# A change to a kernel

A Trainium2 kernel in raw Bass. Each change is traced through the code before it is run; then its result is given, and at the end why.

## The inputs

From the reference program:

~~~python
kernel_name = 'mk_prb_d1_jaxref_r4_de8ee5'
~~~

The reference program's inputs, by name, type and shape:

~~~text
L0_attn_X: float32 [8, 512, 256]
L0_attn_Wq: float32 [16, 256, 128]
L0_attn_bq: float32 [16, 128]
L0_attn_Wk: float32 [16, 256, 128]
L0_attn_bk: float32 [16, 128]
L0_attn_Wv: float32 [16, 256, 64]
L0_attn_bv: float32 [16, 64]
L0_attn_Wo: float32 [1024, 256]
L0_attn_bo: float32 [256]
L0_attn_gamma: float32 [256]
L0_attn_beta: float32 [256]
L0_attn_lam: float32 []
L0_ffn_switch_w: float32 [256, 8]
L0_ffn_switch_b: float32 [8]
L0_ffn_w1: float32 [8, 256, 1024]
L0_ffn_b1: float32 [8, 1024]
L0_ffn_w2: float32 [8, 1024, 256]
L0_ffn_b2: float32 [8, 256]
~~~

## The kernel

This version passes the check below. Parts that the changes do not touch are left out, as marked.

~~~python
from contextlib import ExitStack
import concourse.bass as bass
from concourse import mybir
F32 = mybir.dt.float32
F32R = mybir.dt.float32r
I32 = mybir.dt.int32
U32 = mybir.dt.uint32
ALU = mybir.AluOpType
ACT = mybir.ActivationFunctionType
AXX = mybir.AxisListType.X
P, LOG_P = 128, 7
B, S, E = 8, 512, 256
H, D = 16, 64
T = B * S
NT = T // P
KT = E // P
EPS = 1e-5
SCALE = float(D) ** -0.5
OUT_SCALE = 1.0 - 0.8
NE, F = 8, 1024
# ... lines 21 to 26 left out
FS = FFN_TILE // P
PAIRS = H // 2
QT = S // P
TPP = 2 * QT
ITERS = B * PAIRS // 2
WQK = KT * 2 * 2 * P
WPAIR = WQK + KT * 2 * D
C_ID, C_UP, C_T = 0, P, 2 * P
C_TOKEN = C_T + FFN_TILES
CONSTS = C_TOKEN + NT
WHOLE = PAIRS // 2
SC = SLOTS // P
M_HIGH, M_UNIT = P, P + 48
M_PAIR = M_UNIT + NT
MARKS = M_PAIR + NE * PAIR_TILES
def width(n):
    return FS if n < PAIR_TILES else 1
MOMENT_STEPS, RECIPROCAL_STEP = 9, 5
def moments_first(nc, step, stats, mom):
    v = nc.vector
    mean, dif, ve, rec = (mom[:, k, :] for k in (0, 2, 3, 4))
    v.tensor_tensor(mean, stats[:, :, 1], stats[:, :, 4], ALU.add)
    v.tensor_tensor(dif, stats[:, :, 1], stats[:, :, 4], ALU.subtract)
    step(v.tensor_tensor(ve, stats[:, :, 2], stats[:, :, 5], ALU.add))
    v.tensor_scalar(mean, mean, 0.5, None, ALU.mult)
    v.tensor_scalar(dif, dif, 0.5, None, ALU.mult)
    step(v.tensor_scalar(ve, ve, 1.0 / E, EPS, ALU.mult, ALU.add))
    step(v.tensor_tensor(dif, dif, dif, ALU.mult))
    step(v.tensor_tensor(ve, ve, dif, ALU.add))
    step(v.reciprocal(rec, ve))
def moments_second(nc, dve, step, mom, s_root, roots):
    v = nc.vector
    rstd, dif, ve, root = (mom[:, k, :] for k in (1, 2, 3, 5))
    dve.wait_ge(s_root, roots)
    step(v.tensor_tensor(dif, root, root, ALU.mult))
    step(v.tensor_tensor(dif, dif, ve, ALU.mult))
    step(v.tensor_scalar(dif, dif, -0.5, 1.5, ALU.mult, ALU.add))
    step(v.tensor_tensor(rstd, root, dif, ALU.mult))
GROUP = 2 * P
GROUPS = T // GROUP
PER_BATCH = S // GROUP
X_PAIRS, X_STEP = (3, 5), 3
MAGIC, NEWTON = 1597463007.0, 3
WARM = (12, 8)
LATER_STEPS = QT + 7 + 3 * NEWTON
EX = 3
WVC = 2 * P + NE
ROUTE_FROM = 452
ROUTE_OPS = (1,) * 8 + (0, 0, 2, 1) + (2,) * 8 + (1,) * 6 + (2,) * 2 + (1,) * 5
ONE_HOTS_FROM = 480
POOL_HOTS = 20
def front_stage(nc, ins, wp_d, xn_d, oW_d, oP_d, consts, slot_u, prob, tile_expert, token, ahead, s_ost):
    with ExitStack() as ctx:
        def sb(name, shape, dt=F32):
            return ctx.enter_context(nc.sbuf_tensor(name, shape, dt))
        def ps(name, shape):
            return ctx.enter_context(nc.psum_tensor(name, shape, F32))
        def sem(name):
            return ctx.enter_context(nc.semaphore(name))
        def then(first, second):
            with ExitStack() as early:
                was = [early.enter_context(nc.sbuf_tensor(*x)) for x in first]
            return was, [ctx.enter_context(nc.sbuf_tensor(*x)) for x in second]
        tne = [P, NT, NE]
        with ExitStack() as early:
            xl = [early.enter_context(nc.sbuf_tensor(f"xl{b}", [P, KT, S], F32R)) for b in (1, 0)][::-1]
            xn = early.enter_context(nc.sbuf_tensor("xn", [P, 2, S], F32))
        with ExitStack() as early:
            _, exr, oh, inc, exc, ones, col, den, line, column, column_u, high_hot, low_hot, marks, plan = (
                early.enter_context(nc.sbuf_tensor(name, shape, U32 if name == "column_u" else F32))
                for name, shape in (
                    ("xl_last", [P, KT, S]), ("ex_r", tne), ("oh", tne), ("inc", [P, NE, NT]), ("exc", [P, NE, NT]),
                    ("ones", [P, P]), ("col", [P, NT]), ("den", [P, NT]), ("line", [P, NT]), ("column", [P, NT]),
                    ("column_u", [P, NT]), ("high_hot", [P, NT, SC]), ("low_hot", [P, NT, P]),
                    ("marks", [P, MARKS]), ("plan", [P, 14 * NE])))
        sb("x_home", [P, 2, T])
        flat = exr[:, :, :].rearrange("p t e -> p (t e)")
        units_of = flat[:, 0:NE * NT].rearrange("p (e j) -> p e j", j=NT)
        pairs_of = flat[:, 0:NE * PAIR_TILES].rearrange("p (e j) -> p e j", j=PAIR_TILES)
        past = flat[:, 0:FFN_TILES * NE].rearrange("p (n e) -> p n e", e=NE)
        lg = sb("lg", tne)
        xh = [sb(f"xh{b}", [P, KT, S], F32R) for b in range(2)]
        w = [sb(f"w{j}", [P, 2, WQK], F32R) for j in range(2)]
        raw = [sb(f"raw{j}", [P, WQK]) for j in range(2)]
        wv_raw, wv = then([(f"wv_raw{a}", [P, 2, KT, WVC], F32) for a in range(2)],
                          [(f"wv{a}", [P, 2, KT, WVC], F32R) for a in range(2)])
        bias = sb("bias", [P, PAIRS, 4])
        bias_of = {"q": 0, "k": 2}
        bv = sb("bv", [P, PAIRS * P])
        lam = sb("lam", [P, 1])
        parts = {"q": [sb(f"q_parts{u}", [P, 2, S], F32R) for u in range(2)],
                 "k": [sb(f"k_parts{u}", [P, 2, S], F32R) for u in range(2)]}
        qs = [[sb(f"qs{j}{u}", [P, 2, S], F32R) for u in range(2)] for j in range(2)]
        ks = [[sb(f"ks{j}{u}", [P, 2, 2, S], F32R) for u in range(2)] for j in range(2)]
        v = [sb(f"v{a}", [P, QT, 2 * P]) for a in range(2)]
        stats = [sb(f"stats{i}", [P, QT, 6]) for i in range(2)]
        mom = [sb(f"mom{i}", [P, 8, QT]) for i in range(2)]
        ex = sb("e", [P, EX, 2, S])
        pm = sb("pm", [P, 4, S])
        oT = ahead.oT
        oT_whole = oT[:, 0, :, :].bitcast(F32)
        pT = [[sb(f"pT{j}{u}", [P, QT, S]) for u in range(2)] for j in range(2)]
        nmax = sb("nmax", [P, 2, 2])
        rsum, rrec = sb("rsum", [P, 4, 2]), sb("rrec", [P, 4, 2])
        sw, swb, weight = sb("sw", [P, KT, NE]), sb("swb", [P, NE]), sb("weight", [P, NE])
        units, pairs, pair_end, pair_stop, pair_base, less, singles, single_end, limit, single_at, shift = (
            plan[:, k * NE:(k + 1) * NE] for k in range(11))
        te_f = plan[:, 11 * NE:11 * NE + FFN_TILES]
        p_score = [ps(f"p_score{a}", [P, 2, S]) for a in range(2)]
        p_tr, p_pv = ps("p_tr", [P, QT, P]), ps("p_pv", [P, S])
        p_proj = [ps(f"p_proj{a}", [P, S]) for a in range(2)]
        pX = [(p_score[0][:, n, :] if n < PER_BATCH else p_pv[:, :]).rearrange("p (k s) -> p k s", s=GROUP)
              for n in range(PER_BATCH + 1)]
        p_token = p_proj[0][:, 0:SC]
        ahead.p_last = p_pv
        pC, pR = (p_proj[1][:, a * NT * NE:(a + 1) * NT * NE].rearrange("p (t e) -> p t e", e=NE) for a in range(2))
        s_const, s_sw, s_bias = sem("n_const"), sem("n_sw"), sem("n_bias")
        s_x = [sem(f"n_x{n}") for n in range(GROUPS)]
        s_xst, s_stat, s_m, s_root, s_xn = sem("n_xst"), sem("n_stat"), sem("n_mom"), sem("n_root"), sem("n_xn")
        s_xnd, s_later = sem("n_xnd"), sem("n_later")
        s_xtr, s_swhi, s_swlo = sem("n_xtr"), sem("n_swhi"), sem("n_swlo")
        s_raw, s_rawv = [sem(f"w_raw{a}") for a in range(2)], [sem(f"w_rawv{a}") for a in range(2)]
        s_wvhi, s_wvlo = sem("w_vhi"), sem("w_vlo")
        s_wqs = sem("w_qs")
        s_wqhi, s_wqlo, s_wst = sem("w_qhi"), sem("w_qlo"), [sem(f"w_st{j}") for j in range(2)]
        s_ones, s_slots, s_hot, s_table, s_token, s_hot_dve = (sem(f"r_{x}") for x in ("ones", "slots", "hot", "table", "token", "hot_dve"))
        s_marks = sem("r_marks")
        s_lg, s_rd, s_re, s_rank, s_route = sem("r_lg"), sem("r_dve"), sem("r_exp"), sem("r_rank"), sem("r_route")
        s_w, s_wv = [sem(f"a_w{j}") for j in range(2)], [sem(f"a_wv{a}") for a in range(2)]
        s_dup = [[sem(f"a_dup{j}{u}") for u in range(2)] for j in range(2)]
        s_xhi, s_xlo = sem("a_xhi"), sem("a_xlo")
        s_proj, s_hi, s_lo, s_vp, s_v = sem("a_proj"), sem("a_hi"), sem("a_lo"), sem("a_vp"), sem("a_v")
        s_score, s_max, s_exp = sem("a_score"), sem("a_max"), sem("a_exp")
        s_rec, s_e2, s_comb = sem("a_rec"), sem("a_e2"), sem("a_comb")
        s_tr, s_pT, s_pv, s_ohi, s_o = sem("a_tr"), sem("a_pT"), sem("a_pv"), sem("a_ohi"), sem("a_o")
        s_lam, s_bq, s_bv = sem("a_lam"), sem("a_bq"), sem("a_bv")
        ident = consts[:, C_ID:C_ID + P]
        upper = consts[:, C_UP:C_UP + P]
        LAG = 4
        DUPS = 8
        NPAIRS = 2 * ITERS
        STEPS = NPAIRS * TPP
        SHIFTED, ONEHOT = 2, 8
        EXP_STEP, RANK_STEP, ONES_STEP = ROUTE_FROM + 2, ROUTE_FROM + 10, ROUTE_FROM - TPP
        RANK_PAIR = RANK_STEP // TPP
        ORDER = ("q0", "k0", "q1", "k1")
# ... lines 173 to 178 stand in the diff
        def low_hot_of(c):
            return low_hot[:, c, :]
        def batch_of(pair):
            return pair // PAIRS
        def whole(pair):
            return pair % PAIRS < WHOLE
        def parted(pair):
            return pair // PAIRS * (PAIRS - WHOLE) + pair % PAIRS - WHOLE + 1
        def one_hot(engine, c, s_done):
            engine.tensor_scalar(low_hot_of(c), marks[:, 0:P], line[:, c:c + 1], None, ALU.is_equal)
            engine.tensor_scalar(high_hot[:, c, :], marks[:, M_HIGH:M_HIGH + SC], column[:, c:c + 1],
                                 consts[:, C_TOKEN + c:C_TOKEN + c + 1], ALU.is_equal, ALU.mult).then_inc(s_done, 1)
        def weights(j, part, what, u, k):
            o = (0 if what == "q" else KT * 2 * P) + k * 2 * P + u * P
            return w[j][:, part, o:o + P]
        def x_part(batch, part, k, a, b):
            if part == 0:
                return xh[batch % 2][:, k, a:b]
            return xl[batch % 2][:, k, a:b]
        def wv_of(pair, part, of=wv):
            return of[pair // 2 % 2][:, part, :, pair % 2 * P:(pair % 2 + 1) * P]
        def unit_of(pair):
            return (0, 1) if pair == 0 else (pair + 1,) if pair + 1 < NPAIRS else ()
        def with_logits(n):
            return n // 2 % QT == 0
        def v_banks(n):
            own = bank_of(n, "v")
            if n == 0:
                return [(p_tr[:, :, :].rearrange("p k s -> p (k s)"), 0), (p_pv[:, :], 0)]
            return [(own[:, :], 0), (p_pv[:, :], 0)] if with_logits(n) else [(own[:, :], 0), (own[:, :], 2 * P)]
        def raw_x(n):
            a = n % PER_BATCH * GROUP
            return xn[:, :, a:a + GROUP]
        def bank_of_x(n):
            return pX[min(n, PER_BATCH)]
        def group_at(pair):
            if pair % PAIRS in X_PAIRS and batch_of(pair) + 1 < B:
                return PER_BATCH * (batch_of(pair) + 1) + X_PAIRS.index(pair % PAIRS)
            return None
        def normed(n):
            return 2 * n + 2 - PER_BATCH if n >= PER_BATCH else n + 1
        x_v = ins["x"].rearrange("(n s p) e -> n p s e", s=2, p=P)
        xn_v = xn_d.rearrange("(n s p) e -> n p s e", s=2, p=P)
        HALF = KT * 2 * P
        def spread_by(queue, u, what, pair, maps=range(2)):
            j = pair % 2
            src = parts[what][u]
            for m in maps:
# ... lines 227 to 233 stand in the diff
                        queue.dma_start(ks[j][u][half * D:(half + 1) * D, m, :, :].bitcast(F32),
                                        a[:, :, :].bitcast(F32)).then_inc(s_dup[j][u], 16)
        block = ctx.enter_context(nc.Block())
        @block.sync
        def _(sp):
            def load_x(n):
                if n >= PER_BATCH and n % PER_BATCH == 0:
                    sp.wait_ge(s_xst, 16 * n)
                    sp.wait_ge(s_xtr, n)
                sp.dma_start(raw_x(n), x_v[n]).then_inc(s_x[n], 16)
            def load_raw(pair):
                if pair >= 2:
                    sp.wait_ge(s_wqlo, 2 * (pair - 2) + 2)
                sp.dma_start(raw[pair % 2][:, :], ins["w_attn"][pair, :, 0:WQK]).then_inc(s_raw[pair % 2], 16)
            def load_raw_v(pair):
                if pair >= 4:
                    sp.wait_ge(s_vp, 2 * (pair // 2 - 2) + 2)
                    sp.wait_ge(s_wst[pair % 2], 32 * ((pair - 4) // 2 + 1))
                sp.dma_start(wv_of(pair, 1, wv_raw),
                             ins["w_attn"][pair, :, WQK:WPAIR].rearrange("p (k d) -> p k d", d=P)
                             ).then_inc(s_rawv[pair % 2], 16)
            def store_w(pair):
                j = pair % 2
                sp.wait_ge(s_wvlo, pair + 1)
                sp.dma_start(wp_d[pair, :, :, WQK:WPAIR].rearrange("p a (k d) -> p a k d", d=P),
                             wv[pair // 2 % 2][:, :, :, j * P:(j + 1) * P].bitcast(F32)).then_inc(s_wst[j], 16)
                sp.wait_ge(s_wqlo, 2 * pair + 2)
                sp.dma_start(wp_d[pair, :, :, 0:WQK], w[j][:, :, :].bitcast(F32)).then_inc(s_wst[j], 16)
            def load_w(pair):
                j = pair % 2
                sp.wait_ge(s_proj, 4 * (pair - 2) + 4)
                if pair < PAIRS + 2:
                    sp.wait_ge(s_wst[j], 32 * (PAIRS // 2))
                sp.dma_start(w[j][:, :, :].bitcast(F32), wp_d[pair % PAIRS, :, :, 0:WQK]).then_inc(s_w[j], 16)
            def load_wv(it):
                a = it % 2
                sp.wait_ge(s_vp, 2 * (it - 2) + 2)
                for c in range(2):
                    if it < QT + 2:
                        sp.wait_ge(s_wst[c], 32 * (it - 1))
                    sp.dma_start(wv[a][:, :, :, c * P:(c + 1) * P].bitcast(F32),
                                 wp_d[(2 * it + c) % PAIRS, :, :, WQK:WPAIR].rearrange("p a (k d) -> p a k d", d=P)
                                 ).then_inc(s_wv[a], 16)
            def spread(u, what, pair):
                n = 4 * pair + 2 * u + (what == "k")
                sp.wait_ge(s_lo, n + 1)
                spread_by(sp, u, what, pair)
            def store_o(pair):
                batch = batch_of(pair)
                sp.wait_ge(s_o, pair + 1)
                h, a, b = pair % PAIRS, batch * PER_BATCH, (batch + 1) * PER_BATCH
                if whole(pair):
                    sp.dma_start(oW_d[:, a:b, h, :], oT_whole).then_inc(s_ost, 16)
                else:
                    sp.dma_start(oP_d[:, a:b, h - WHOLE, :, :], oT[:, :, :, :].bitcast(F32)).then_inc(s_ost, 16)
            load_x(0)
            load_x(1)
            sp.dma_start(consts[:, :], ins["consts"]).then_inc(s_const, 16)
            load_raw(0)
            sp.dma_start(bias[:, :, :], ins["attn_bias"]).then_inc(s_bias, 16)
            sp.dma_start(lam[:, :], ins["lam"]).then_inc(s_bias, 16)
            load_raw_v(0)
            load_raw(1)
            load_raw_v(1)
# ... lines 298 to 314 left out
            for pair in range(NPAIRS):
                if pair == NPAIRS - PAIRS:
# ... lines 317 to 320 left out
                if pair + 1 < NPAIRS:
# ... lines 322 to 329 left out
                if pair + 1 < NPAIRS:
# ... lines 331 to 335 left out
                if pair + 1 < NPAIRS:
                    spread(1, "k", pair + 1)
                if PAIRS <= pair + 3 < NPAIRS:
# ... lines 339 to 343 left out
            sp.wait_ge(s_proj, 4 * NPAIRS)
            sp.wait_ge(s_vp, NPAIRS)
# ... lines 346 to 351 left out
            store_o(NPAIRS - 2)
        @block.gpsimd
        def _(pool):
# ... lines 355 to 368 left out
            for e in range(NE):
                last_op = nc.gpsimd.memset(weight[:, e:e + 1], float(NE - e))
            last_op.then_inc(s_ones, 1)
# ... lines 372 to 388 left out
                nc.gpsimd.tensor_scalar(e2, e2, rrec[:, g % 4, 1:2], lam[:, 0:1], ALU.mult, ALU.mult).then_inc(s_e2, 1)
                if g == 4:
                    low_v(2)
                if st == 6 and pair + 3 < PAIRS:
                    low_v(pair + 3)
                if pair + 2 < PAIRS:
                    if st == 3:
                        low_qk(pair + 2, 0)
                    if st == 5:
                        low_qk(pair + 2, 1)
                if st == X_STEP and group_at(pair):
                    store_xn(group_at(pair))
                if g == ONES_STEP:
                    pool.wait_ge(s_proj, 4 * (pair + 1))
                    pool.wait_ge(s_xst, 16 * GROUPS)
                    nc.gpsimd.memset(ones[:, :], 1.0).then_inc(s_ones, 1)
                if 0 <= g - ONE_HOTS_FROM < POOL_HOTS:
                    if g == ONE_HOTS_FROM:
                        pool.wait_ge(s_slots, 1)
                        pool.wait_ge(s_marks, 16)
                    one_hot(nc.gpsimd, g - ONE_HOTS_FROM, s_hot)
                if g == STEPS - 4:
                    pool.wait_ge(s_token, 1)
                    pool.wait_ge(s_xst, 16 * GROUPS)
                    ahead.gather(pool, 0, 0)
                if g == STEPS - 3:
                    ahead.gather(pool, 0, 1)
            for s in range(FS):
                ahead.gather(pool, 1, s)
        @block.scalar
        def _(act):
            def high_v(pair):
                act.wait_ge(s_rawv[pair % 2], 16 * (pair // 2 + 1))
                nc.scalar.copy(wv_of(pair, 0), wv_of(pair, 1, wv_raw)).then_inc(s_wvhi, 1)
            def scale_q(pair):
                act.wait_ge(s_raw[pair % 2], 16 * (pair // 2 + 1))
                wq = raw[pair % 2][:, 0:HALF]
                nc.scalar.activation(wq, wq, ACT.Identity, scale=SCALE).then_inc(s_wqs, 1)
            def high_qk(pair, half):
                a, b = half * HALF, (half + 1) * HALF
                if half == 0:
                    act.wait_ge(s_wqs, pair + 1)
                    if pair >= 2:
                        act.wait_ge(s_proj, 4 * (pair - 2) + 4)
                        act.wait_ge(s_wst[pair % 2], 32 * (pair // 2))
                nc.scalar.copy(w[pair % 2][:, 0, a:b], raw[pair % 2][:, a:b]).then_inc(s_wqhi, 1)
            def root():
                act.wait_ge(s_m, RECIPROCAL_STEP)
                nc.scalar.activation(mom[0][:, 5, :], mom[0][:, 4, :], ACT.Sqrt).then_inc(s_root, 1)
            def normalise(n):
                act.wait_ge(s_m, MOMENT_STEPS + 1)
                tile = raw_x(n)[:, 0, :]
                nc.scalar.activation(tile, tile, ACT.Identity, bias=mom[0][:, 6, 2 * n:2 * n + 1],
                                     scale=mom[0][:, 1, 2 * n:2 * n + 1]).then_inc(s_xn, 1)
            def x_high(n):
                batch, c = n // PER_BATCH, n % PER_BATCH * GROUP
                act.wait_ge(s_xtr, n + 1)
                if batch >= 2:
                    act.wait_ge(s_proj, 4 * PAIRS * (batch - 1))
                    act.wait_ge(s_vp, PAIRS * (batch - 1))
                nc.scalar.copy(xh[batch % 2][:, :, c:c + GROUP], bank_of_x(n)).then_inc(s_xhi, 1)
            def high_part(pair, what):
                n = 4 * pair + ORDER.index(what)
                u, j = int(what[1]), pair % 2
                act.wait_ge(s_proj, n + 1)
                if pair >= 1:
                    act.wait_ge(s_dup[1 - j][u], 16 * DUPS * ((pair - 1) // 2 + 1))
                if n == 0:
                    act.wait_ge(s_bq, 1)
                b = bias[:, pair % PAIRS, bias_of[what[0]] + u:bias_of[what[0]] + u + 1]
                nc.scalar.activation(parts[what[0]][u][:, 0, :], bank_of(pair, what)[:, :],
                                     ACT.Identity, bias=b).then_inc(s_hi, 1)
            def copy_pT(g):
                pair, st = g // TPP, g % TPP
                act.wait_ge(s_tr, g + 1)
                if st == 0 and pair >= 2:
                    act.wait_ge(s_pv, pair - 1)
                qt = st % QT
                nc.scalar.copy(pT[pair % 2][st // QT][:, :, qt * P:(qt + 1) * P], p_tr[:, :, :]).then_inc(s_pT, 1)
            def copy_o(pair):
                act.wait_ge(s_pv, pair + 1)
                if pair >= 1:
                    act.wait_ge(s_ost, 16 * pair)
                if whole(pair):
                    nc.scalar.copy(oT_whole, p_pv[:, :].rearrange("p (g s) -> p g s", s=GROUP)).then_inc(s_o, 1)
                else:
                    nc.scalar.copy(oT[:, :, 0, :], p_pv[:, :].rearrange("p (g s) -> p g s", s=GROUP)).then_inc(s_ohi, 1)
            root()
            for n in range(PER_BATCH):
                normalise(n)
            scale_q(0)
            high_qk(0, 0)
            for n in range(PER_BATCH):
                x_high(n)
            high_qk(0, 1)
            high_v(0)
            high_part(0, "q0")
            high_part(0, "k0")
            act.wait_ge(s_lo, 2)
            spread_by(act, 0, "k", 0, (0,))
            act.wait_ge(s_sw, 16)
            nc.scalar.copy(wv[0][:, 0, :, 2 * P:WVC], sw[:, :, :]).then_inc(s_swhi, 1)
            high_part(0, "q1")
            high_part(0, "k1")
            high_v(1)
            scale_q(1)
            high_qk(1, 0)
            high_qk(1, 1)
            for g in range(STEPS):
                pair, st = g // TPP, g % TPP
                if st == 2 and pair >= 2:
                    copy_o(pair - 2)
                what = AT_STEP.get(st - 1)
                if what and pair + 1 < NPAIRS:
                    high_part(pair + 1, what)
                if st == X_STEP + 1 and group_at(pair):
                    x_high(group_at(pair))
                if g >= LAG:
                    copy_pT(g - LAG)
                for m in range(2):
                    act.wait_ge(s_max, g + 1)
                    if m == 0 and g >= EX:
                        act.wait_ge(s_comb, g - EX + 1)
                    nc.scalar.activation(ex[:, g % EX, m, :], p_score[g % 2][:, m, :], ACT.Exp,
                                         bias=nmax[:, g % 2, m:m + 1],
                                         accum_out=rsum[:, g % 4, m:m + 1]).then_inc(s_exp, 1)
                if g == EXP_STEP:
                    act.wait_ge(s_rd, SHIFTED)
                    nc.scalar.activation(exr[:, :, :], lg[:, :, :], ACT.Exp).then_inc(s_re, 1)
                if g == 3:
                    high_v(2)
                if st == 5 and pair + 3 < PAIRS:
                    high_v(pair + 3)
# ... lines 522 to 541 left out
            copy_o(NPAIRS - 2)
# ... lines 543 to 550 left out
        def _(dve):
# ... lines 552 to 631 left out
            def routing():
# ... lines 633 to 669 left out
                for e in range(NE):
                    last_op = vec.tensor_tensor_scan(inc[:, e, :], ones[:, 0:NT], cnt[:, e, :], 0.0,
                                                     ALU.mult, ALU.add)
                step(last_op)
# ... lines 674 to 785 left out
            def add_bv(n):
# ... lines 787 to 790 left out
                rows = bv[:, 2 * P * (it % QT):2 * P * (it % QT + 1)]
                banks = v_banks(n)
                if not with_logits(n):
                    vec.tensor_tensor(v[it % 2][:, 2 * half:2 * half + 2, :],
                                      banks[0][0].rearrange("p (t d) -> p t d", d=2 * P),
                                      rows.unsqueeze(1).to_broadcast([P, 2, 2 * P]), ALU.add).then_inc(s_v, 1)
                    return
                for s, (bank, o) in enumerate(banks):
                    t = n // PAIRS * QT + 2 * half + s
                    vec.tensor_tensor(lg[:, t, :], bank[:, 2 * P:WVC], swb[:, :], ALU.add).then_inc(s_lg, 1)
                    last_op = vec.tensor_tensor(v[it % 2][:, 2 * half + s, :], bank[:, 0:2 * P], rows, ALU.add)
                last_op.then_inc(s_v, 1)
# ... lines 803 to 829 left out
            for g in range(STEPS):
# ... lines 831 to 834 left out
                vec.tensor_reduce(nmax[:, g % 2, :], p_score[g % 2][:, :, :], AXX, ALU.max,
# ... lines 836 to 839 left out
                if what and pair + 1 < NPAIRS:
# ... lines 841 to 846 left out
                if st == V_STEP + 1 and pair + 1 < NPAIRS:
# ... lines 848 to 883 left out
            low_o(NPAIRS - 2)
# ... lines 885 to 889 left out
        def _(pe):
            def transpose_x(n):
# ... lines 892 to 896 left out
                for k in range(KT):
                    for s in range(2):
                        last_op = nc.tensor.transpose(bank_of_x(n)[:, k, s * P:(s + 1) * P],
                                                      raw_x(n)[:, s, k * P:(k + 1) * P], ident)
                last_op.then_inc(s_xtr, 1)
# ... lines 902 to 904 left out
                for _ in range(count):
                    nc.tensor.transpose(p_tr[:, 0, :], ident, ident)
            def ranks():
                pe.wait_ge(s_ones, 2)
                pe.wait_ge(s_lo, 4 * (RANK_PAIR + 1) + 3)
                pe.wait_ge(s_rd, ONEHOT)
                nc.tensor.matmul(pR, upper, oh[:, :, :], start=True, stop=True)
                nc.tensor.matmul(pC, ones[:, :], oh[:, :, :], start=True, stop=True).then_inc(s_rank, 1)
            def project(pair, what):
                n = 4 * pair + ORDER.index(what)
                j, u, batch = pair % 2, int(what[1]), batch_of(pair)
                bank = bank_of(pair, what)
                if what == "q0":
                    if pair >= 1:
                        pe.wait_ge(s_lo, 4 * pair - 1)
                    if pair == RANK_PAIR + 2:
                        pe.wait_ge(s_rd, ONEHOT + 3)
                    if pair < PAIRS:
                        pe.wait_ge(s_wqlo, 2 * pair + 1)
                    else:
                        pe.wait_ge(s_w[j], 16 * ((pair - PAIRS) // 2 + 1))
                    pe.wait_ge(s_xlo, PER_BATCH * (batch + 1))
                elif what == "k0":
                    if pair >= 1:
                        pe.wait_ge(s_lo, 4 * pair)
                    if pair < PAIRS:
                        pe.wait_ge(s_wqlo, 2 * pair + 2)
                elif what == "q1":
                    pe.wait_ge(s_lo, 4 * pair + 2)
                elif pair >= 1:
                    pe.wait_ge(s_v, pair + 1)
                else:
                    pe.wait_ge(s_lo, 1)
                for k in range(KT):
                    for c, (a, b) in enumerate(((0, 0), (0, 1), (1, 0))):
                        last_op = nc.tensor.matmul(bank[:, :], weights(j, a, what[0], u, k), x_part(batch, b, k, 0, S),
                                                   start=(k == 0 and c == 0), stop=(k == KT - 1 and c == 2))
                last_op.then_inc(s_proj, 1)
            def values(n):
                it, half = n // 2, n % 2
                batch, columns = batch_of(2 * it), WVC if with_logits(n) else 2 * P
                if n >= 1:
                    pe.wait_ge(s_lo, 4 * n + 1)
                    pe.wait_ge(s_v, n)
                if with_logits(n) and n >= 3:
                    pe.wait_ge(s_o, n - 2)
                if it < QT:
                    pe.wait_ge(s_wvlo, 2 * it + 2)
                    pe.wait_ge(s_swlo, 1)
                else:
                    pe.wait_ge(s_wv[it % 2], 32 * ((it - QT) // 2 + 1))
                pe.wait_ge(s_xlo, PER_BATCH * (batch + 1))
                for s, (bank, o) in enumerate(v_banks(n)):
                    c = (2 * half + s) * P
                    for k in range(KT):
                        for i, (a, b) in enumerate(((0, 0), (0, 1), (1, 0))):
                            last_op = nc.tensor.matmul(bank[:, o:o + columns], x_part(batch, a, k, c, c + P),
                                                       wv[it % 2][:, b, k, 0:columns],
                                                       start=(k == 0 and i == 0), stop=(k == KT - 1 and i == 2))
                last_op.then_inc(s_vp, 1)
            def scores(g):
                pair, st = g // TPP, g % TPP
                j, u, qt = pair % 2, st // QT, st % QT
                if qt == 0:
# ... lines 969 to 979 stand in the diff
                if g == 0:
                    pe.wait_ge(s_v, 1)
                if g >= 1:
                    pe.wait_ge(s_pT, g)
                for k in range(QT):
                    last_op = nc.tensor.transpose(p_tr[:, k, :], pm[:, g % 4, k * P:(k + 1) * P], ident)
                last_op.then_inc(s_tr, 1)
            def times_v(pair, key_tiles):
                j, it = pair % 2, pair // 2
                if key_tiles[0] == 0:
                    pe.wait_ge(s_pT, (pair + 1) * TPP)
                    pe.wait_ge(s_v, 2 * it + 2)
                    if pair + 2 < NPAIRS and with_logits(pair + 2):
                        pe.wait_ge(s_v, pair + 3)
                    if pair >= 1:
                        pe.wait_ge(s_o, pair)
                    if group_at(pair + 1):
                        pe.wait_ge(s_xlo, group_at(pair + 1) + 1)
                for k in key_tiles:
                    for u in range(2):
                        c = j * P + u * D
                        last_op = nc.tensor.matmul(p_pv[u * D:(u + 1) * D, :], v[it % 2][:, k, c:c + D],
                                                   pT[j][u][:, k, :], start=(k == 0), stop=(k == QT - 1))
                if key_tiles[-1] == QT - 1:
                    last_op.then_inc(ahead.s_last_pv if pair == NPAIRS - 1 else s_pv, 1)
            def find_tokens(quarter):
                if quarter == 0:
                    pe.wait_ge(s_lo, 4 * NPAIRS)
                    pe.wait_ge(s_v, NPAIRS)
                    pe.wait_ge(s_hot, POOL_HOTS)
                    pe.wait_ge(s_hot_dve, NT - POOL_HOTS)
                for c in range(NT // 4 * quarter, NT // 4 * (quarter + 1)):
                    last_op = nc.tensor.matmul(p_token, low_hot_of(c), high_hot[:, c, :],
                                               start=(c == 0), stop=(c == NT - 1))
                if quarter == 3:
                    last_op.then_inc(s_table, 1)
            def first_transposes():
                pe.wait_ge(s_token, 1)
                pe.wait_ge(ahead.landed["xs"][0], 16 * FS)
                for k in range(KT):
                    for s in range(FS):
                        last_op = nc.tensor.transpose(ahead.p_x[0][:, k, s * P:(s + 1) * P],
                                                      ahead.tiles["xs"][0][s][:, k * P:(k + 1) * P], ident)
                last_op.then_inc(ahead.s_tr, 1)
            pe.wait_ge(s_const, 16)
            keep_warm(WARM[0])
            for n in range(PER_BATCH):
                transpose_x(n)
            keep_warm(WARM[1])
            for what in ORDER:
                project(0, what)
            for g in range(STEPS):
                pair, st = g // TPP, g % TPP
                scores(g)
                if g >= LAG:
                    transposes(g - LAG)
                if st == PV_FIRST and 1 <= pair < NPAIRS - 1:
                    times_v(pair - 1, (0, 1))
                if st == PV_LAST and pair >= 2:
                    times_v(pair - 2, (2, 3))
                if pair == NPAIRS - 1 and st in FIND_AT:
                    find_tokens(FIND_AT.index(st))
                if g == RANK_STEP:
                    ranks()
                if st in AT_STEP and pair + 1 < NPAIRS:
# ... lines 1045 to 1047 left out
                if st == V_STEP and pair + 1 < NPAIRS:
# ... lines 1049 to 1052 left out
            times_v(NPAIRS - 2, (0, 1))
            transposes(STEPS - 3)
            times_v(NPAIRS - 2, (2, 3))
# ... lines 1056 to 1058 left out
            times_v(NPAIRS - 1, range(QT))
class Ahead:
    def __init__(self, nc, ins, xn_d, tile_expert, token, oT, warm, sem):
        sems = {k: [sem(f"f_{k}{j}") for j in range(2)] for k in ("xs", "w1", "w2", "b1", "b2")}
        self.oT, self.warm = oT, warm
        self.s_tr, self.s_xhi, self.s_xlo = sem("f_tr"), sem("f_xhi"), sem("f_xlo")
        self.s_w1hi, self.s_w1lo = sem("f_w1hi"), sem("f_w1lo")
        self.s_last_pv, self.s_last_hi, self.s_last_lo = sem("a_last_pv"), sem("a_last_hi"), sem("a_last_lo")
# ... lines 1067 to 1069 left out
        with ExitStack() as early:
            def two(name, shape, dt=F32):
                return [early.enter_context(nc.sbuf_tensor(f"{name}_{j}", shape, dt)) for j in range(2)]
# ... lines 1073 to 1078 left out
        with ExitStack() as early:
            for bank in range(6):
                early.enter_context(nc.psum_tensor(f"bank{bank}", [P, S], F32))
            self.p_x = [early.enter_context(nc.psum_tensor(f"p_x{j}", [P, KT, FFN_TILE], F32)) for j in range(2)]
    def expert(self, sp, n):
        return sp.value_load(self.tile_expert[0:1, bass.ds(n, 1)], min_val=0, max_val=NE - 1)
    def load(self, sp, j, name, e):
        dst, src = self.tiles[name][j], self.ins[name][bass.ds(e, 1)]
        if len(dst.shape) == 3:
            sp.dma_start(dst[:, :, :], src.rearrange("a p k f -> (a p) k f")).then_inc(self.landed[name][j], 16)
        else:
            sp.dma_start(dst[:, :], src.rearrange("a p f -> (a p) f")).then_inc(self.landed[name][j], 16)
# ... lines 1091 to 1096 left out
def ffn_and_output_stage(nc, ins, ys_d, oW_d, oP_d, consts, tile_expert, slot_u, prob, ahead, s_oT, out):
    with ExitStack() as ctx:
        def sb(name, shape, dt=F32):
            return ctx.enter_context(nc.sbuf_tensor(name, shape, dt))
        def ps(name, shape):
            return ctx.enter_context(nc.psum_tensor(name, shape, F32))
        def sem(name):
            return ctx.enter_context(nc.semaphore(name))
# ... lines 1105 to 1111 left out
        def then(first, second):
            with ExitStack() as early:
                was = [early.enter_context(nc.sbuf_tensor(*x)) for x in first]
            return was, [ctx.enter_context(nc.sbuf_tensor(*x)) for x in second]
# ... lines 1116 to 1118 left out
        of = [sb(f"of{c}", [P, WHOLE, G]) for c in range(2)]
# ... lines 1120 to 1132 left out
        rows, bo_rows, bop = sb("rows", [P, 3, E]), sb("bo_rows", [P, E]), sb("bop", [P, E], F32R)
        ones, ones_r = sb("out_ones", [P, P]), sb("ones_r", [P, P], F32R)
        gamma, beta = rows[:, 1, :], rows[:, 2, :]
# ... lines 1136 to 1145 left out
        def sems(name):
            return [sem(f"{name}{j}") for j in range(2)]
        s_xs, s_w1, s_w2, s_b1, s_b2 = (ahead.landed[k] for k in ("xs", "w1", "w2", "b1", "b2"))
        s_st = sems("f_st")
        s_wo, s_rows_in, s_ones, s_scaled = sem("o_wo"), sem("o_rows"), sem("o_ones"), sem("o_scaled")
        s_wohi, s_wolo, s_bo = sem("o_wohi"), sem("o_wolo"), sem("o_bo")
        s_mean, s_centred = sem("o_mean"), sem("o_centred")
        s_op, s_of = [sem(f"o_op{c}") for c in range(OPS)], [sem(f"o_of{c}") for c in range(2)]
        s_ohi, s_olo = sem("o_hi"), sem("o_lo")
        s_x, s_ff, s_ost = ([sem(f"o_{w}{r}") for r in range(R)] for w in ("x", "ff", "st"))
        s_oy, s_sq, s_d, s_root = sem("o_y"), sem("o_sq"), sem("o_d"), sem("o_root")
        s_xb, s_base, s_t, s_out = sem("o_xb"), sem("o_base"), sem("o_t"), sem("o_out")
        s_h, s_gelu, s_y, s_yb = sem("f_h"), sem("f_gelu"), sem("f_y"), sem("f_yb")
        s_tr, s_xhi, s_xlo, s_w1hi, s_w1lo = ahead.s_tr, ahead.s_xhi, ahead.s_xlo, ahead.s_w1hi, ahead.s_w1lo
        s_hhi, s_hlo = sem("f_hhi"), sem("f_hlo")
        s_w2hi, s_w2lo, s_w2lo_dve = sem("f_w2hi"), sem("f_w2lo"), sem("f_w2lo_dve")
        s_w2hi_rest, s_w2lo_half, s_w1hi_act = sem("f_w2hi_rest"), sem("f_w2lo_half"), sem("f_w1hi_act")
# ... lines 1163 to 1217 left out
        block = ctx.enter_context(nc.Block())
        @block.sync
        def _(sp):
# ... lines 1221 to 1266 left out
            def first_of_output():
                sp.dma_start(wo[:, :, :], ins["wo"]).then_inc(s_wo, 16)
                sp.dma_start(rows[:, :, :], ins["out_rows"]).then_inc(s_rows_in, 16)
# ... lines 1270 to 1343 left out
        def _(act):
# ... lines 1345 to 1385 left out
            def output_weights(n):
                if n == WO_FROM + 4:
                    act.wait_ge(s_centred, 3)
                    nc.scalar.copy(wop[:, 0, :, :], wo[:, :, :]).then_inc(s_wohi, 1)
                    nc.scalar.copy(bop[:, :], rows[:, 0, :]).then_inc(s_wohi, 1)
# ... lines 1391 to 1415 left out
            for i, groups in enumerate(OUT_TURNS):
                for k, n in enumerate(groups):
# ... lines 1418 to 1423 left out
        def _(dve):
# ... lines 1425 to 1454 left out
            def body(t):
# ... lines 1456 to 1467 left out
                early = t.half_follows()
                if early:
# ... lines 1470 to 1472 left out
                for g in range(HG):
# ... lines 1474 to 1481 left out
                    if t.has(1) and not t.first() and not t.second():
                        if g < KT and not early:
# ... lines 1484 to 1499 left out
            def output_weights(n):
                half = PAIRS // 2
                if n == WO_FROM:
                    dve.wait_ge(s_rows_in, 16)
                    v.tensor_scalar(rows[:, 1:3, :], rows[:, 1:3, :], OUT_SCALE, None, ALU.mult).then_inc(s_scaled, 1)
                    dve.wait_ge(s_wo, 16)
                    v.tensor_reduce(wo_mean[:, 0:half], wo[:, 0:half, :], AXX, ALU.add).then_inc(s_mean, 1)
                    v.tensor_reduce(bo_mean[:, :], rows[:, 0, :], AXX, ALU.add).then_inc(s_mean, 1)
                elif n == WO_FROM + 1:
# ... lines 1509 to 1513 left out
                    v.tensor_scalar(rows[:, 0, :], rows[:, 0, :], bo_mean[:, 0:1], None, ALU.subtract
# ... lines 1515 to 1520 left out
                elif n in (WO_FROM + 5, WO_FROM + 6):
                    a = half * (n - WO_FROM - 5)
                    if a == 0:
# ... lines 1524 to 1526 left out
                        v.tensor_tensor(bo_rows[BO_LOW:BO_LOW + 1, :], rows[BO_LOW:BO_LOW + 1, 0, :],
# ... lines 1528 to 1563 left out
            for i, groups in enumerate(OUT_TURNS):
# ... lines 1565 to 1593 left out
                for k, n in enumerate(groups):
                    result(n, m, k)
        @block.tensor
        def _(pe):
            def transposes(n, j, half, fresh, fs):
# ... lines 1599 to 1601 left out
                for k in range(KT):
                    for s in range(fs):
                        last_op = nc.tensor.transpose(p_x[j][:, k, s * P:(s + 1) * P],
                                                      xs[j][s][:, k * P:(k + 1) * P], ident)
                last_op.then_inc(s_tr, 1)
            def hidden(t):
# ... lines 1608 to 1610 left out
                for g in range(HG):
                    if t.after(1) or g >= 2:
                        pe.wait_ge(s_gelu, (n * HG + g - 1) * 2)
                    for f in range(2 * g, 2 * g + 2):
                        for k in range(KT):
                            for c, (a, b) in enumerate(THREE):
                                last_op = nc.tensor.matmul(
# ... lines 1618 to 1620 left out
                    last_op.then_inc(s_h, 1)
                    if g == X_AT and t.x_in_middle():
                        transposes(n + 1, 1 - j, t.half_next, t.first(), t.fs_next)
            def outputs(n, j, fresh, fs, last=False):
# ... lines 1625 to 1631 left out
                for s in range(fs):
                    for f in range(FT):
                        if last and f == HALF_F:
                            pe.wait_ge(s_w2lo_dve, 1)
                        for c, (a, b) in enumerate(THREE):
                            last_op = nc.tensor.matmul(
                                p_y[j][:, s, :], hp[j][:, a, f, s * P:(s + 1) * P], w2p[j][:, b, f, :],
                                start=(f == 0 and c == 0), stop=(f == FT - 1 and c == 2))
                last_op.then_inc(s_y, 1)
# ... lines 1641 to 1650 left out
            for n in range(GROUPS):
# ... lines 1652 to 1654 left out
                for s in range(2):
                    nc.tensor.matmul(p_o[r][:, s, :], ones_r[:, :], bop[:, :], start=True, stop=False)
                    for k in range(PAIRS - 1, -1, -1):
# ... lines 1658 to 1661 left out
                        for i, (e, f) in enumerate(THREE):
                            last_op = nc.tensor.matmul(
                                p_o[r][:, s, :], op[c][:, k, e, s * P:(s + 1) * P], wop[:, f, k, :],
                                start=False, stop=(k == 0 and i == 2))
                last_op.then_inc(s_oy, 1)
def build(nc, ins, out):
# ... lines 1668 to 1672 left out
    with ExitStack() as ctx:
        def sb(name, shape, dt=F32):
            return ctx.enter_context(nc.sbuf_tensor(name, shape, dt))
# ... lines 1676 to 1680 left out
        s_oT = ctx.enter_context(nc.semaphore("a_ost"))
        ahead = Ahead(nc, ins, xn_d, tile_expert, token, oT, warm, lambda name: ctx.enter_context(nc.semaphore(name)))
        front_stage(nc, ins, wp_d, xn_d, oW_d, oP_d, consts, slot_u, prob, tile_expert, token, ahead, s_oT)
        ffn_and_output_stage(nc, ins, ys_d, oW_d, oP_d, consts, tile_expert, slot_u, prob, ahead, s_oT, out)
def kernel(L0_attn_X, L0_attn_Wq, L0_attn_bq, L0_attn_Wk, L0_attn_bk, L0_attn_Wv, L0_attn_bv, L0_attn_Wo,
# ... lines 1686 to 1705 left out
    arrays = {
# ... lines 1707 to 1711 left out
        "w_attn": np.concatenate([by_pair(L0_attn_Wq, 2 * D), by_pair(L0_attn_Wk, 2 * D),
                                  by_pair(L0_attn_Wv, D)], axis=2),
        "attn_bias": np.concatenate([a(L0_attn_bq).T.reshape(P, PAIRS, 2), a(L0_attn_bk).T.reshape(P, PAIRS, 2)],
                                    axis=2),
        "bv": wide(a(L0_attn_bv).reshape(H * D)),
# ... lines 1717 to 1726 left out
    ins = {k: nc.dram_tensor("in_" + k, x.shape, F32, kind="ExternalInput").ap() for k, x in arrays.items()}
# ... lines 1728 to 1731 left out
~~~

## The check

Each version is built for the chip and then run in the instruction-level simulator with its race detector on. The run must end, and the outputs must be finite and agree with the reference within bounds. A version can fail by a data race, a semaphore race, a deadlock, NaN or inf, wrong values, a read of memory that it has not written, or a refusal by the build. The simulator fills memory that was never written with NaN and refuses most reads of bytes that still belong to an earlier tile.

## Change 1, to the kernel above

~~~diff
--- before.py
+++ after.py
@@ -173,6 +173,7 @@
         AT_STEP = {0: "q0", 2: "k0", 4: "q1", 6: "k1"}
         V_STEP = 3
         PV_FIRST, PV_LAST = 5, 1
+        BY_ROWS, TERMS = (PV_LAST + 1, PV_FIRST + 1), ((0, 0), (0, 1), (1, 0))
         FIND_AT = (0, 2, 3, 4)
         def bank_of(pair, what):
             return p_proj[(5 * pair + ("q0", "k0", "v", "q1", "k1").index(what)) % 2]
@@ -227,7 +228,8 @@
                 a = src[m * D:(m + 1) * D]
                 if what == "q":
                     for part in range(2):
-                        queue.dma_start(qs[j][u][part * D:(part + 1) * D, m, :].bitcast(F32),
+                        half = part if m == 0 else 1 - part
+                        queue.dma_start(qs[j][u][half * D:(half + 1) * D, m, :].bitcast(F32),
                                         a[:, part, :].bitcast(F32)).then_inc(s_dup[j][u], 16)
                 else:
                     for half in range(2):
@@ -969,11 +971,18 @@
                     pe.wait_ge(s_dup[j][u], 16 * DUPS * (pair // 2 + 1))
                 if g >= 2:
                     pe.wait_ge(s_exp, 2 * g - 2)
-                for m in range(2):
-                    for part in range(2):
-                        last_op = nc.tensor.matmul(p_score[g % 2][:, m, :],
-                                                   qs[j][u][:, m, qt * P:(qt + 1) * P], ks[j][u][:, m, part, :],
-                                                   start=(part == 0), stop=(part == 1))
+                if st in BY_ROWS:
+                    for i, (a, b) in enumerate(TERMS):
+                        for half in range(2):
+                            m, rows = half if a == 0 else 1 - half, slice(half * D, (half + 1) * D)
+                            last_op = nc.tensor.matmul(p_score[g % 2][:, m, :], qs[j][u][rows, m, qt * P:(qt + 1) * P],
+                                                       ks[j][u][rows, m, b, :], start=(i == 0), stop=(i == 2))
+                else:
+                    for m in range(2):
+                        for part in range(2):
+                            last_op = nc.tensor.matmul(p_score[g % 2][:, m, :],
+                                                       qs[j][u][:, m, qt * P:(qt + 1) * P], ks[j][u][:, m, part, :],
+                                                       start=(part == 0), stop=(part == 1))
                 last_op.then_inc(s_score, 1)
             def transposes(g):
                 pe.wait_ge(s_comb, g + 1)
~~~

### Trace

1. The hunks, in diff order.
   - Hunk 1 adds `BY_ROWS = (PV_LAST + 1, PV_FIRST + 1)` = (2, 6) and `TERMS = ((0,0),(0,1),(1,0))`, which are Python constants.
   - Hunk 2, in `spread_by`, changes the destination partitions of the q copies into `qs[j][u]`. The source and the `s_dup[j][u]` increment are kept.
   - Hunk 3, in `scores`, replaces four 128-row matmuls at st 2 and 6 with six 64-row matmuls into the two banks of `p_score[g % 2]`. The else branch is the old code. `s_score` still rises once, on the last matmul.

2. Hunk 1: `AT_STEP` and `V_STEP` are unchanged. TPP = 2*QT = 8, so st runs 0..7, and 2 and 6 both occur. For st=2, u=0 and qt=2; for st=6, u=1 and qt=2. `BY_ROWS` is used only in `scores`. In the printed lines `TERMS` is used only there as well.

3. Hunk 2, destination layout. `parts["q"][u]` is [P, 2, S], with rows m*64..m*64+63 holding map m and the middle index holding high (0) or low (1).
   - m=0: part 0 goes to rows 0-63 and part 1 to rows 64-127.
   - m=1: half = 1 - part, so part 0 (high) goes to rows 64-127 and part 1 (low) to rows 0-63.
   All four (half, m) blocks are written once each, so no block stays unwritten and none is written twice.

4. Does the count in `s_dup` still match? The q copies are 2 maps x 2 parts = 4. The k copies are 4, judging by DUPS = 8, since the k loop header is only partly printed and is not changed. The wait `16 * DUPS * (pair // 2 + 1)` for pair 0 is 128 = 8 * 16. It demands the full count of every copy, so which copy lands in which half does not matter. The count closes.

5. Is the reuse of `qs[j][u]` by pair+2 still ordered? The copies of map 1 now exchange halves, but the old matmuls read all 128 rows of `qs[j][u][:, m, ...]`, so the old ordering had to cover both halves of both maps. The new reads stay within the same u, j and steps. Their completion is still signalled by `s_score` on the last matmul. The Trainium skill's tensor engine page says MATMULs start and end in program order, concurrent tiles included, so one increment on the last one is sound.

6. Does the else branch still compute the right score? For m=1, rows 0-63 now hold q low and rows 64-127 q high. `ks[j][u]` holds k part b of map m in both halves, since its copies write `half` 0 and 1 from the same `a`. The contraction over 128 rows gives (q_high + q_low)·k_part, whichever half holds which part. With part 0 and 1 summed, the value is the same as before. This branch closes.

7. The new branch by hand, for g=2 (pair 0, st 2). Banks: bank A is `p_score[0][:, 0, :]` and bank B is `p_score[0][:, 1, :]`. Each is 512 fp32 = 2 KiB, so one bank each.
   - M1: i=0, (0,0), half 0: m=0, rows 0-63, bank A, start.
   - M2: i=0, half 1: m=1, rows 64-127, bank B, start.
   - M3: i=1, (0,1), half 0: m=0, rows 0-63, bank A.
   - M4: i=1, half 1: m=1, rows 64-127, bank B.
   - M5: i=2, (1,0), half 0: m=1, rows 0-63, bank B, stop.
   - M6: i=2, half 1: m=0, rows 64-127, bank A, stop.

8. Are the operands the right parts? M1 and M3 read m=0 rows 0-63, which is q high. M2 and M4 read m=1 rows 64-127, which is q high by step 3. M5 reads m=1 rows 0-63, which is q low, and M6 reads m=0 rows 64-127, also q low. The k parts are 0, 1, 0. Each bank gets high·high + high·low + low·high. Only low·low is dropped, the same three-term form `project` uses. Values would be fine.

9. Accumulation bits: each bank has one start (M1 or M2) and one stop (M6 or M5). The groups are interleaved but in different banks. A clear by `first_mm` covers only its own 2 KiB bank, so neither clears the other. This closes.

10. Operand legality: both operands of each matmul start at the same partition, 0 or 64, and span 64 rows. 64 is an allowed start, so the row tile follows from the operands. Output M=128 and N=512 fit one bank. Nothing printed forbids fp32r with 64 rows.

11. Do neighbouring matmuls on the tensor engine now meet in one bank? In the old code every matmul of `scores` used all 128 rows, so two of them could not run side by side on different row tiles. Now the row halves are separate tiles. The Trainium skill's tensor engine page says matmuls in different row groups run concurrently, with starts about 4 ns apart.
   - M1 with M2: rows differ and banks A and B differ. Clean.
   - M3 with M4: the same, clean.
   - M4 with M5: M4 is on rows 64-127 writing bank B, and M5 is on rows 0-63 writing bank B. M5's row tile is freed by M3, not M4, so M5 may stream while M4 is still streaming.
   Both write all 128 partitions of `p_score[0][:, 1, :]`, hence the same bank in every quadrant.

12. Does anything separate M4 from M5? The loop body holds only `nc.tensor.matmul`. There is no wait, no semaphore between terms, and no full-height matmul between them. The PSUM page states that different row tiles are not able to access the same bank at the same time, that software must synchronise them, and that two such writes raise `PSUM_COLLISION` from 4 fp32 columns up. Here there are 512 columns. Queue order does not help, because matmuls that start in order still overlap across row tiles.

13. Does M6 meet the same problem? M6 (rows 64-127, bank A) follows M4 on its own row tile. The other writers of bank A are M1 and M3, on rows 0-63; M3 ends before M4 does, and M5 on rows 0-63 writes bank B. M5 with M6 is clean. The fault is the exchange of m at i=2, met at M4/M5.

14. Cross-engine edges: `s_exp >= 2g - 2` still frees the bank pair read by exp g-2 (at g=2, both exps of step 0). The max and exp readers wait on work signalled after M6. These close. After M6, the following matmul or transpose writes a different PSUM tensor (`p_tr`, or `p_proj` and `p_pv` later), so no further same-bank pair appears there.

15. Weighing: the q layout, the counts, the three terms and the accumulation flags all hold. The fault found is at g=2, the first BY_ROWS step: M4 and M5 come from different row tiles, write one PSUM bank back to back, and nothing orders them. It recurs at every st 2 and st 6. The forecast is a PSUM bank conflict reported as a race. The remaining doubt is whether the check follows concurrency between row tiles; if it does not, the values are right and the version passes.

Verdict before the run: it fails with a data race (chance of passing: 36 in 100).

### Result

The version failed with a data race.

~~~text
PsumBankConflict: PSUM bank conflict (core 0): PE WRITE(p_score0) and the earlier PE WRITE(p_score0) both use PSUM bank 1, partitions 0-31, and nothing orders them: the earlier instruction is PE instruction #82 and engine PE is only synchronized with PE instructions through #56. PSUM collision: two Tensor Engine matmuls from different row tiles (stationary operands at SBUF partitions 64 and 0, tiling mode 64x128) write the same PSUM bank quadrant (partitions 0-127 and 0-127) without ordering. The PE array runs different row tiles of one tiling mode concurrently; on trn2 this is NRT error 1004 (PSUM_COLLISION) at 4 or more fp32 columns per matmul and silently wrong sums at 1-2 columns.
Prior Instruction I-13298 :  PE Matmult out=[dt.float32@p_score0_set+512:[[1024, 128], [1, 512]]] in=[dt.float32r@ks00_set+132608:[[2048, 64], [1, 512]], dt.float32r@qs00_set+66304:[[1024, 64], [1, 128]]] start_tensor_calc=False stop_tensor_calc=False tile_size=(64, 128) tile_position=(64, 0) 
Current Instruction I-13299 :  PE Matmult out=[dt.float32@p_score0_set+512:[[1024, 128], [1, 512]]] in=[dt.float32r@ks00_set+1024:[[2048, 64], [1, 512]], dt.float32r@qs00_set+768:[[1024, 64], [1, 128]]] start_tensor_calc=False stop_tensor_calc=True tile_size=(64, 128) tile_position=(0, 0) 
~~~

## Trying a fix

Steps 11 and 12 found it: I-13298 is M4 (`tile_position=(64, 0)`, `p_score0` offset 512) and I-13299 is M5 (`tile_position=(0, 0)`, same bank). Each map should be finished from one row half; its two high-`ks` terms fit one 128-row matmul.

~~~diff
--- before.py
+++ after.py
@@ -174,5 +174,5 @@
         V_STEP = 3
         PV_FIRST, PV_LAST = 5, 1
-        BY_ROWS, TERMS = (PV_LAST + 1, PV_FIRST + 1), ((0, 0), (0, 1), (1, 0))
+        BY_ROWS = (PV_LAST + 1, PV_FIRST + 1)
         FIND_AT = (0, 2, 3, 4)
         def bank_of(pair, what):
@@ -973,9 +973,11 @@
                     pe.wait_ge(s_exp, 2 * g - 2)
                 if st in BY_ROWS:
-                    for i, (a, b) in enumerate(TERMS):
-                        for half in range(2):
-                            m, rows = half if a == 0 else 1 - half, slice(half * D, (half + 1) * D)
-                            last_op = nc.tensor.matmul(p_score[g % 2][:, m, :], qs[j][u][rows, m, qt * P:(qt + 1) * P],
-                                                       ks[j][u][rows, m, b, :], start=(i == 0), stop=(i == 2))
+                    for m in range(2):
+                        nc.tensor.matmul(p_score[g % 2][:, m, :], qs[j][u][:, m, qt * P:(qt + 1) * P],
+                                         ks[j][u][:, m, 0, :], start=True, stop=False)
+                    for m in range(2):
+                        rows = slice(m * D, (m + 1) * D)
+                        last_op = nc.tensor.matmul(p_score[g % 2][:, m, :], qs[j][u][rows, m, qt * P:(qt + 1) * P],
+                                                   ks[j][u][rows, m, 1, :], start=False, stop=True)
                 else:
                     for m in range(2):
~~~

Within a step, the 64-row tiles write different banks: map 0 from rows 0-63, map 1 from rows 64-127, both holding q high. The full-height matmul adds high·high and low·high, so the three terms stay. `s_score` still rises once. The remaining risk is the switch from 128 to 64 rows inside one bank: the message names only row tiles of one tiling mode, so it should count as ordered. Chance of passing: 84 in 100.

The patched version passed the check.

The run confirms that the check accepts a full-height matmul followed by 64-row tiles in one bank without a wait; the patched version was not run on a chip. The patch cures the fault: no bank is written from both row halves in separate 64-row tiles. It gives up part of the change, since two of the three terms are back in one 128-row matmul and only high·low runs by rows.

## Why change 1 failed

The deciding rule is on the Trainium skill's PSUM page: different row tiles may not write one bank at the same time, and software must order them. Queue order is not enough. The kernel before the change used all 128 rows in each score matmul, so it had no row tiles here.

A chip would be harmed too: the page gives error 1004 at 4 or more fp32 columns, and here there are 512.

The trace in hindsight. Steps 11 and 12 decided it. Step 13 clears M3 against M6 on bank A, although they also come from different row tiles. Its argument is that M6 queues behind M4, which ends after M3. The message stops at the first pair, so whether the checker would flag M3 and M6 was not tested. The result settles the doubt in step 15: the checker does follow concurrency between row tiles. Step 4 says that the `k` loop header is only partly printed, which is false: hunk 2 prints `for half in range(2):`, inside the printed `for m in maps:`, so the four `k` copies can be counted directly and agree with `DUPS = 8`. In the patched version each bank gets 64-row matmuls from one row half only, so neither M4/M5 nor M3/M6 has a counterpart there.

To carry over. When full-height matmuls are split into row tiles, list for every PSUM bank and 32-partition quadrant the start partition of the operands of each matmul that writes it. If two row tiles of one tiling mode meet in one bank and quadrant with nothing but queue order between them, that order does not make it safe.
